# A change to a kernel

A Trainium2 kernel in Tile. Each change is traced through the code before it is run; then its result is given, and at the end why.

## The inputs

From the reference program:

~~~python
kernel_name = 'mk_gnn_preln_d1_gnn_r8_719f78'
~~~

The reference program's inputs, by name, type and shape:

~~~text
x: float32 [12500, 128]
src: int32 [212500]
dst: int32 [212500]
edge_attr_128: float32 [212500, 128]
edge_weight1: float32 [212500, 1]
L0_gnn_Wq: float32 [128, 128]
L0_gnn_bq: float32 [128]
L0_gnn_Wk: float32 [128, 128]
L0_gnn_bk: float32 [128]
L0_gnn_Wv: float32 [128, 128]
L0_gnn_bv: float32 [128]
L0_gnn_Wo: float32 [128, 128]
L0_gnn_bo: float32 [128]
L0_gnn_lam: float32 []
~~~

## The kernel

This version passes the check below. Parts that the changes do not touch are left out, as marked.

~~~python
from contextlib import ExitStack
import concourse.bass as bass
import concourse.tile as tile
from concourse import mybir
from concourse._compat import with_exitstack
F32 = mybir.dt.float32
BF = mybir.dt.bfloat16
I32 = mybir.dt.int32
AF = mybir.ActivationFunctionType
ALU = mybir.AluOpType
AX = mybir.AxisListType
PSUM = bass.MemoryType.PSUM
# ... lines 13 to 20 left out
def general_path(ctx: ExitStack, tc: tile.TileContext, x, src, dst, edge_attr,
                              edge_weight, Wq, bq, Wk, bk, Wv, bv, Wo, bo, lam, out):
    nc = tc.nc
    N, F = x.shape
    E = src.shape[0]
    P = 128
    NH = -(-N // P)
    NREST = N - (NH - 1) * P
    NPART, NFIN = 14, 7
# ... lines 30 to 32 left out
    B = 4
# ... lines 34 to 40 left out
    consts = ctx.enter_context(tc.tile_pool(name="consts", bufs=1))
# ... lines 42 to 45 left out
    jp = consts.tile([P, P], I32, name="jp")
    nc.gpsimd.iota(jp, pattern=[[1, P]], base=0, channel_multiplier=-1)
    ident = consts.tile([P, P], F32, name="ident")
    nc.vector.tensor_scalar(ident, jp, 0.0, None, op0=ALU.is_equal)
# ... lines 50 to 52 left out
    nc.vector.tensor_scalar(ident_hi, ident, float(P), None, op0=ALU.mult)
# ... lines 54 to 58 left out
    nc.gpsimd.iota(slots, pattern=[[1, P]], base=0, channel_multiplier=0,
                   allow_small_or_imprecise_dtypes=True)
# ... lines 61 to 69 left out
    def node_rows(t, lo, hi):
        return t[lo * P:hi * P, :].rearrange("(h p) f -> p h f", p=P)
    nc.vector.memset(x_sb[:, NH - 1, :], 0.0)
    for lo in range(0, NH, NPART):
        hi = min(lo + NPART, NH - 1)
        nc.sync.dma_start(x_sb[:, lo:hi, :], node_rows(x, lo, hi))
# ... lines 76 to 87 left out
    with tc.tile_pool(name="wload", bufs=2) as wload, \
            tc.tile_pool(name="wps", bufs=2, space=PSUM) as wps:
        for w, to in ((Wq, wqv[:, 0, :]), (Wv, wqv[:, 1, :]), (Wk, wk), (Wo, wo)):
# ... lines 91 to 99 left out
    src_i = edges.tile([P, J + 1], I32, name="src_i")
    dst_i = edges.tile([P, J + 1], I32, name="dst_i")
# ... lines 102 to 105 left out
    with tc.tile_pool(name="prep", bufs=1) as prep:
        nc.vector.memset(dst_i[:, J:], 0)
        per_edge(dst, dst_i)
        part = prep.tile([P, J + 1], I32, name="part")
# ... lines 110 to 112 left out
        part = prep.tile([P, J + 1], I32, name="part2")
# ... lines 114 to 116 left out
        weight = prep.tile([P, J + 1], F32, name="weight")
        nc.vector.memset(weight[:, J:], 1.0)
        per_edge(edge_weight.rearrange("e o -> (e o)"), weight)
        lam_sb = prep.tile([P, 1], F32, name="lam_sb")
        nc.sync.dma_start(lam_sb, lam[None, :].to_broadcast([P, 1]))
        nc.gpsimd.tensor_tensor(att, weight, lam_sb.to_broadcast([P, J + 1]), op=ALU.pow)
        blank = prep.tile([P, C * R], F32, name="blank")
# ... lines 124 to 126 left out
    def one_hots(pool, j, nb, p):
        oh_lo = pool.tile([P, B, P], BF, name="oh_lo")
        oh_hi = pool.tile([P, B, NH], BF, name="oh_hi")
        for b in range(nb):
            nc.vector.tensor_scalar(oh_lo[:p, b, :], slots[:p, :], lo_b[:p, j + b:j + b + 1], None,
                                    op0=ALU.is_equal)
            nc.vector.tensor_scalar(oh_hi[:p, b, :], slots[:p, :NH], hi_b[:p, j + b:j + b + 1], None,
                                    op0=ALU.is_equal)
        return oh_lo, oh_hi
    with tc.tile_pool(name="node", bufs=2) as node, \
            tc.tile_pool(name="node_ps", bufs=2, space=PSUM) as node_ps, \
            tc.tile_pool(name="hist", bufs=4) as hist, \
            tc.tile_pool(name="hist_ps", bufs=1, space=PSUM) as hist_ps:
        for lo in range(0, NH, NPART):
            mean = node.tile([P, NPART, 2], F32, name="mean")
            inv = node.tile([P, NPART, 1], F32, name="inv")
            for i in range(NPART):
                stats = node.tile([P, 6], F32, name="stats", bufs=4)
                nc.vector.bn_stats(stats, x_sb[:, lo + i, :])
                nc.vector.bn_aggr(mean[:, i, :], stats)
            nc.scalar.activation(inv, mean[:, :, 1:2], AF.Sqrt, bias=eps)
            nc.vector.reciprocal(inv, inv)
            q_sb = node.tile([P, NPART, F], F32, name="q_sb")
            for i in range(NPART):
                h = node.tile([P, F], F32, name="h", bufs=3)
                nc.vector.tensor_scalar(h, x_sb[:, lo + i, :], mean[:, i, 0:1], inv[:, i, :],
                                        op0=ALU.subtract, op1=ALU.mult)
                h_ps = node_ps.tile([P, P], F32, name="h_ps")
                nc.tensor.transpose(h_ps, h, ident)
                hT = node.tile([P, P], F32, name="hT", bufs=3)
                nc.scalar.activation(hT, h_ps, AF.Relu)
                qv_ps = node_ps.tile([P, 2, F], F32, name="qv_ps")
# ... lines 159 to 176 left out
        before = hist.tile([P, 1], F32, name="before", bufs=1)
        nc.vector.tensor_copy(before, before_ps)
        nc.vector.tensor_scalar(end, upto, before, None, op0=ALU.add)
        nc.vector.tensor_sub(start, end, degree)
    def to_rows(pool, at, shape, name):
        p = shape[0]
        a = pool.tile([P] + shape[1:], I32, name=name + "_a")
        b = pool.tile([P] + shape[1:], I32, name=name + "_b")
        c = pool.tile([P] + shape[1:], I32, name=name + "_c")
        nc.vector.tensor_scalar(a[:p], at, P - 1, 4, op0=ALU.bitwise_and, op1=ALU.logical_shift_left)
        nc.vector.tensor_scalar(b[:p], at, 7, C - 1, op0=ALU.logical_shift_right, op1=ALU.bitwise_and)
        nc.vector.tensor_scalar(c[:p], at, 11, 11, op0=ALU.logical_shift_right,
# ... lines 189 to 192 left out
    with tc.tile_pool(name="work", bufs=3) as work, \
            tc.tile_pool(name="tables", bufs=3) as tables, \
            tc.tile_pool(name="edge_ps", bufs=1, space=PSUM) as edge_ps:
        whole = edge_attr[:J * P, :].rearrange("(p j) f -> p j f", p=P)
        table = start
        for j, nb, p in groups:
# ... lines 199 to 213 left out
            for b in range(nb):
# ... lines 215 to 217 left out
                nc.tensor.matmul(same_ps[:p, b, :p], lo_b[:p, j + b:j + b + 1].to_broadcast([p, p]),
                                 ident_b[:p, :p], start=True, stop=False)
                nc.tensor.matmul(same_ps[:p, b, :p], hi_b[:p, j + b:j + b + 1].to_broadcast([p, p]),
# ... lines 221 to 225 left out
            at = work.tile([P, 2, B], F32, name="at")
            for b in range(nb):
# ... lines 228 to 231 left out
                nc.vector.scalar_tensor_tensor(same[:p, :p], same_ps[:p, b, :p],
                                               dst_f[:p, j + b:j + b + 1], earlier[:p, :p],
                                               op0=ALU.is_equal, op1=ALU.mult,
                                               accum_out=at[:p, 0, b:b + 1])
            for b in range(nb):
                own = work.tile([P, NH], F32, name="own", bufs=2)
                nc.vector.scalar_tensor_tensor(own[:p], slots[:p, :NH], hi_b[:p, j + b:j + b + 1],
                                               first_ps[:p, b, :], op0=ALU.is_equal, op1=ALU.mult,
                                               accum_out=at[:p, 1, b:b + 1])
            place = work.tile([P, B], I32, name="place")
            nc.vector.tensor_add(place[:p, :nb], at[:p, 0, :nb], at[:p, 1, :nb])
# ... lines 243 to 253 left out
            nc.vector.tensor_mul(prod[:p, :nb, 0:2, :], qq[:p, :nb, :, :],
                                 k_ps[:p, :nb, None, :].to_broadcast([p, nb, 2, F]))
# ... lines 256 to 261 left out
            nc.scalar.copy(line[:p, :nb, DST:],
                           dst_f[:p, j:j + nb, None].to_broadcast([p, nb, R - DST]))
# ... lines 264 to 270 left out
    W = 512
    NB = W // P
    lists = ordered.rearrange("(g s e c) r -> s e g (c r)", g=4, s=NS, e=P)
    kept = states.rearrange("(g s e c) r -> s e g c r", g=4, s=NS, e=P)
    with tc.tile_pool(name="scan", bufs=2) as scan, \
            tc.tile_pool(name="scan_ps", bufs=2, space=PSUM) as scan_ps, \
            tc.tile_pool(name="back_ps", bufs=2, space=PSUM) as back_ps:
        last_d, last_m, last_den, last_num = None, None, None, None
        for s in range(NS):
            ls = scan.tile([P, 4, C, R], F32, name="ls", bufs=3)
            nc.sync.dma_start(ls.rearrange("p g c r -> p g (c r)"), lists[s])
            for c0 in range(0, C, NB):
# ... lines 283 to 285 left out
                for to, lo, n in ((logit, 0, R), (weight, ATT, 1), (node_id, DST, 1)):
                    nc.gpsimd.tensor_copy(
                        to.rearrange("p c (g r) -> p g c r", g=4),
                        ls[:, :, c0:c0 + NB, lo:lo + n].to_broadcast([P, 4, NB, R]))
                l_ps = scan_ps.tile([P, W], F32, name="l_ps")
                a_ps = scan_ps.tile([P, W], F32, name="a_ps")
                d_ps = scan_ps.tile([P, W], F32, name="d_ps")
# ... lines 293 to 297 left out
                d = scan.tile([P, W + 1], F32, name="d")
                m = scan.tile([P, W + 1], F32, name="m")
# ... lines 300 to 306 left out
                cut = scan.tile([P, W], F32, name="cut")
                nc.vector.tensor_tensor(cut, d[:, 1:], d[:, :W], op=ALU.not_equal)
                far = scan.tile([P, W], F32, name="far")
                nc.scalar.mul(far, cut, -FAR)
                nc.vector.tensor_tensor_scan(m[:, 1:], far, l_ps, m[:, 0:1], op0=ALU.add, op1=ALU.max)
                fall = scan.tile([P, W], F32, name="fall")
                nc.gpsimd.tensor_tensor(fall, m[:, :W], far, op=ALU.add)
                nc.gpsimd.tensor_tensor(fall, fall, m[:, 1:], op=ALU.subtract)
                keep = scan.tile([P, W], F32, name="keep")
                nc.scalar.activation(keep, fall, AF.Exp, scale=SCALE)
                e = scan.tile([P, W], F32, name="e")
                nc.vector.tensor_sub(e, l_ps, m[:, 1:])
                nc.scalar.activation(e, e, AF.Exp, scale=SCALE)
                ew = scan.tile([P, W], F32, name="ew")
                nc.vector.tensor_mul(ew, e, a_ps)
                den = scan.tile([P, W], F32, name="den")
                num = scan.tile([P, W], F32, name="num")
                nc.vector.tensor_tensor_scan(den, keep, e, 0.0 if last_den is None else last_den,
                                             op0=ALU.mult, op1=ALU.add)
                nc.vector.tensor_tensor_scan(num, keep, ew, 0.0 if last_num is None else last_num,
                                             op0=ALU.mult, op1=ALU.add)
                last_d, last_m = d[:, W:], m[:, W:]
                last_den, last_num = den[:, W - 1:], num[:, W - 1:]
                ts = scan.tile([P, 4, NB, 3, R], F32, name="ts", bufs=3)
                for i, t in enumerate((m[:, 1:], den, num)):
# ... lines 332 to 338 left out
    with tc.tile_pool(name="ends", bufs=1) as ends, \
            tc.tile_pool(name="fin", bufs=2) as fin, \
            tc.tile_pool(name="fin_ps", bufs=2, space=PSUM) as fin_ps:
        valid = ends.tile([P, 4, NH], F32, name="valid")
        pen = ends.tile([P, 4, NH], F32, name="pen")
        spot = ends.tile([P, 4, NH], I32, name="spot")
        some = ends.tile([P, NH], F32, name="some")
        nc.vector.tensor_scalar(some, degree, 0.0, None, op0=ALU.is_gt)
        for g in range(4):
# ... lines 348 to 352 left out
            nc.vector.scalar_tensor_tensor(spot[:, g, :], e_g, -1.0, valid[:, g, :], op0=ALU.add,
                                           op1=ALU.mult)
        nc.vector.tensor_scalar(pen, valid, -1.0, FAR, op0=ALU.add, op1=ALU.mult)
        rows = to_rows(ends, spot, [P, 4, NH], "rows")
        for lo in range(0, NH, NFIN):
# ... lines 358 to 365 left out
            for g in range(4):
                m_g = st[:, :, g, 0:LOG]
                nc.vector.tensor_add(m_g, m_g,
                                     pen[:, g, part, None].to_broadcast([P, NFIN, LOG]))
# ... lines 370 to 374 left out
            for g in range(4):
                w_g = fin.tile([P, NFIN, LOG], F32, name="w_g")
                nc.vector.tensor_sub(w_g, st[:, :, g, 0:LOG], top)
                nc.scalar.activation(w_g, w_g, AF.Exp, scale=SCALE)
# ... lines 379 to 391 left out
            nc.vector.tensor_mul(score, score,
                                 some[:, part, None].to_broadcast([P, NFIN, HEADS]))
            h = fin.tile([P, NFIN, F], F32, name="h")
            nc.vector.tensor_mul(h.rearrange("p n (h d) -> p (n h) d", d=DIM),
                                 v_sb[:, part, :].rearrange("p n (h d) -> p (n h) d", d=DIM),
                                 score.rearrange("p n h -> p (n h)")[:, :, None]
                                 .to_broadcast([P, NFIN * HEADS, DIM]))
            y = fin.tile([P, NFIN, F], F32, name="y")
            for i in range(0, NFIN, B):
# ... lines 401 to 412 left out
                nc.vector.scalar_tensor_tensor(o[:, :nb], o[:, :nb], SLOPE, o[:, :nb], op0=ALU.mult,
                                               op1=ALU.max)
                nc.vector.tensor_add(y[:, i:i + nb], o[:, :nb], x_sb[:, lo + i:lo + i + nb, :])
            hi = min(lo + NFIN, NH - 1)
            nc.sync.dma_start(node_rows(out, lo, hi), y[:, :hi - lo, :])
# ... lines 418 to 420 left out
def ordered_path(ctx: ExitStack, tc: tile.TileContext, flag, x, src, dst, edge_attr, edge_weight,
                 Wq, bq, Wk, bk, Wv, bv, Wo, bo, lam, out):
    nc = tc.nc
    N, F = x.shape
    E = src.shape[0]
    P = 128
    NI = -(-N // P)
    NP = P * NI
    BE, JN = 512, 4
    NB = -(-E // BE)
    S = 5
    T = (NB + S - 1) // S
    G = T - 1
    RB = 4
    RW = NB // RB
    RC = RB * BE
    EL = E - (NB - 1) * BE
    assert S * G + 1 == NB and NB % RB == 0 and EL % JN == 0
    W = 42
    K3 = 3 * W
# ... lines 441 to 443 left out
    NU, CU = NI // 2, 7
    CH = 2 * CU
# ... lines 446 to 454 left out
        of = parts_of(u)
# ... lines 456 to 464 left out
    def pin(inst):
        engine = str(inst.ins.engine)
        if engine in pinned:
            tc.add_manual_dep(inst.ins, pinned[engine], mybir.DependencyInfo(
                mybir.DependencyClass.NoSync, mybir.DependencyReason.DATA), reason="in order")
        pinned[engine] = inst.ins.name
        return inst
    consts = ctx.enter_context(tc.tile_pool(name="consts", bufs=1))
    jp = consts.tile([P, P], I32, name="jp")
    pin(nc.gpsimd.iota(jp, pattern=[[1, P]], base=0, channel_multiplier=-1))
    ident = consts.tile([P, P], F32, name="ident")
    pin(nc.vector.tensor_scalar(ident, jp, 0.0, None, op0=ALU.is_equal))
    eps = consts.tile([P, 1], F32, name="eps")
    pin(nc.vector.memset(eps, EPS))
    root = consts.tile([P, 1], F32, name="root")
    pin(nc.scalar.activation(root, eps, AF.Sqrt))
    third = consts.tile([P, 1], F32, name="third")
    att_t = consts.tile([P, NB, JN], F32, name="att_t")
    threes = att_t.rearrange("p b j -> p (b j)")[:, :W]
    pin(nc.gpsimd.iota(threes, pattern=[[3, W]], base=0, channel_multiplier=-1,
                   allow_small_or_imprecise_dtypes=True))
    nc.vector.tensor_scalar(threes, threes, 0.0, None, op0=ALU.is_le)
    nc.vector.tensor_reduce(third, threes, AX.X, ALU.add)
    before = consts.tile([P, 1], F32, name="before")
    nc.vector.tensor_scalar(before, third, -1.0, None, op0=ALU.mult)
    ones3 = consts.tile([3, P], BF, name="ones3")
    nc.vector.memset(ones3, 1.0)
    wq, wv, wk, wo = [consts.tile([P, F], F32, name=n) for n in ("wq", "wv", "wk", "wo")]
    b3 = consts.tile([3, 3, F], BF, name="b3")
    bv3, bk3, bo3 = [b3[:, i, None, :].to_broadcast([3, JN, F]) for i in range(3)]
    bq_all = consts.tile([P, F], F32, name="bq_all")
    inv = consts.tile([P, NI], F32, name="inv")
    shift = consts.tile([P, NI], F32, name="shift")
    blank = jp.bitcast(F32)[:, :2 * 2 * H3]
    nc.vector.memset(blank, 0.0)
    src_i = consts.tile([P, NB, JN], I32, name="src_i")
    K4 = 1 + S * JN
    shows = consts.tile([K4, JN, S, W], BF, name="shows")
    ends_t = [consts.tile([K4, P], BF, name=f"ends_t{i}") for i in range(2)]
    for to in ends_t:
        nc.vector.memset(to[0:1, :], 1.0)
# ... lines 506 to 512 stand in the diff
    firsts = ends_ab.rearrange("p n i c -> p (n i c)")[:, :FIRST * JN * F].rearrange(
        "p (g j f) -> g p j f", g=FIRST, j=JN)
    end = S * G
    edges = ctx.enter_context(ExitStack())
    gath = edges.enter_context(tc.tile_pool(name="gath", bufs=QQ))
    load = edges.enter_context(tc.tile_pool(name="load", bufs=2))
    def rows_in(to, t, q):
        top, cut = (RW - 1) * RC, 96
        pin(q.dma_start(to[0:cut, :], t[:cut * RC].rearrange("(r c) -> r c", c=RC)))
        pin(q.dma_start(to[cut:RW - 1, :], t[cut * RC:top].rearrange("(r c) -> r c", c=RC)))
        pin(q.dma_start(to[RW - 1:RW, :E - top], t[None, top:E]))
    qqs, st, eas, behind, base_v = {}, {}, {}, {}, {}
    def block_rows(t):
        lo = t if t < G else t - 1
        return lo, slice(0, S * G) if t < G else slice(1, S * G + 1)
    def fetch(t):
        if t >= T:
            return
        at, part = block_rows(t)
        relb = None
        if t < G:
            relb = load.tile([K3, S, BE], BF, name="relb")
            pin(nc.sync.dma_start(relb, rel_d[part].rearrange("(s b) e -> s b e", b=G)
                                  [None, :, at, :].to_broadcast([K3, S, BE])))
        far = load.tile([R, BE + 1], BF, name="far", bufs=4)
        lo = t * BE
        of = bass.AP(far_d.tensor, far_d.offset + lo, [[G * BE, S], [0, H3], [1, BE + 1]])
# ... lines 540 to 544 left out
    def fetch_rows(t, of=range(S)):
# ... lines 546 to 558 left out
    raw = {}
    def gather(g):
        if g < end:
            qq = firsts[g] if g < FIRST else gath.tile([P, JN, F], F32, name="qq")
            s, t = g % S, g // S
            for j in range(JN):
                of, at = (x, raw["i"][t]) if g < RAW else (q_table, src_i)
                rows = pin(nc.gpsimd.indirect_dma_start(
                    out=qq[:, j, :], out_offset=None, in_=of,
                    in_offset=bass.IndirectOffsetOnAxis(
                        ap=at[:, s, j:j + 1] if g < RAW else at[:, s * G + t, j:j + 1], axis=0)))
                if (g - LOOK, j) in behind:
                    tc.add_manual_dep(rows.ins, behind[g - LOOK, j], mybir.DependencyInfo(
                        mybir.DependencyClass.Sync, mybir.DependencyReason.SCHED_ONLY),
                        reason="close behind the products")
            qqs[g] = qq
    few = {}
    def fetch_few():
        few["i"] = consts.tile([EL, 2], I32, name="few_i")
        for i, t in enumerate((src, dst)):
# ... lines 579 to 588 left out
        return t[lo * 2 * P:(lo + n) * 2 * P, :].rearrange("(u p k) c -> p u (k c)", p=P, k=2)
    def nodes_in(to, lo, n, q):
        to = to.rearrange("p (u k) f -> p u (k f)", k=2)
        full = min(lo + n, NU - 1) - lo
        if full < n:
            pin(nc.gpsimd.memset(to[96:, full:, :], 0.0))
            pin(q.dma_start(to[:LAST, full, :],
                            x[(NU - 1) * 2 * P:, :].rearrange("(p k) f -> p (k f)", k=2)))
        pin(q.dma_start(to[:, :full, :], units(x, lo, full, F)))
    with tc.tile_pool(name="prep", bufs=1) as prep, \
            tc.tile_pool(name="node", bufs=2) as node, \
            tc.tile_pool(name="prep_ps", bufs=2, space=PSUM) as prep_ps, \
            tc.tile_pool(name="node_ps", bufs=3, space=PSUM) as node_ps:
        lam_sb = prep.tile([RW, 1], F32, name="lam_sb")
        pin(nc.sync.dma_start(lam_sb, lam[None, :].to_broadcast([RW, 1])))
        w_in = prep.tile([P, 4, F], F32, name="w_in")
        pin(nc.sync.dma_start(w_in[:, 0, :], Wq))
        raw["i"] = []
        for t in range(RT):
            at = prep.tile([P, S, JN], I32, name=f"raw_i{t}")
            pin((nc.sync if t == 0 else nc.scalar).dma_start(
                at, src[:end * BE].rearrange("(s b p j) -> p s b j", s=S, b=G, p=P)[:, :, t, :]))
            raw["i"].append(at)
        tail = E - (RW - 1) * RC
        src_r = prep.tile([RW, RC], I32, name="src_r", tag="step")
# ... lines 614 to 620 stand in the diff
        LOADS = [0, 2, 4] + list(range(CU, NU + 1, CU))
        for lo, hi in zip(LOADS, LOADS[1:]):
            nodes_in(xq[:, 2 * lo:2 * hi, :], lo, hi - lo, nc.sync)
            if lo == 0:
                pin(nc.sync.dma_start(bq_all, bq[None, :].to_broadcast([P, F])))
        rows_in(src_r, src, nc.sync)
        rows_in(weight, edge_weight.rearrange("e o -> (e o)"), nc.sync)
        rows_in(dst_r[:, 1:RC + 1], dst, nc.sync)
        pin(nc.sync.dma_start(dst_r[1:, 0:1], dst[RC - 1:(RW - 1) * RC:RC, None]))
        pin(nc.sync.dma_start(dst_r[:RW - 1, RC + 1:], dst[RC:(RW - 1) * RC + 1:RC, None]))
        b_row = prep.tile([1, 3, F], F32, name="b_row")
        for i, b in enumerate((bv, bk, bo)):
            pin(nc.sync.dma_start(b_row[:, i, :], b[None, :]))
        nc.vector.memset(bases, 0)
        nc.vector.memset(tops, 0)
        nc.vector.memset(heads, N)
        for s in range(S):
            at = s * G * BE
            pin(nc.sync.dma_start(bases[:, :, s:s + 1], dst[None, at:at + G * BE + 1:BE, None]))
            n = min(T, (E - at - HEAD) // BE + 1)
            pin(nc.sync.dma_start(heads[:, :n, s:s + 1],
                                  dst[None, at + HEAD - 1:at + (n - 1) * BE + HEAD:BE, None]))
            n = min(T, (E - at) // BE)
            pin(nc.sync.dma_start(tops[:, :n, s:s + 1],
                                  dst[None, at + BE - 1:at + (n - 1) * BE + BE:BE, None]))
        pin(nc.sync.dma_start(tops[:, T - 1:, S - 1:S], dst[None, E - 1:E, None]))
        for i, w in enumerate((Wv, Wk, Wo)):
            pin(nc.scalar.dma_start(w_in[:, i + 1, :], w))
# ... lines 649 to 666 stand in the diff
                t_ps = prep_ps.tile([P, JN, RW], F32, name="t_ps")
                for j in range(JN):
                    pin(nc.tensor.transpose(t_ps[:, j, :], cols[:, a, j, :], ident[:RW, :RW]))
                pin(nc.vector.tensor_copy(to[:, a:NB:RB, :], t_ps.rearrange("p j r -> p r j")))
        dst_f = dst_r.bitcast(F32)
        src_f = src_r.bitcast(F32)
        rel = dst_f[:, 1:RC + 1]
        got = {}
        def of_tile():
            return prep.tile([P, RC], BF, name="of", tag="of", bufs=2)[:RW]
        def edges_0():
            pin(nc.gpsimd.tensor_copy(src_f, src_r))
            pin(nc.gpsimd.tensor_copy(dst_f, dst_r))
        def edges_1():
            step = got["step"] = prep.tile([RW, RC + 1], F32, name="step", tag="step")
            pin(nc.gpsimd.tensor_sub(step, dst_f[:, 1:], dst_f[:, :RC + 1]))
        def edges_3():
            base_c = prep.tile([RW, RB], F32, name="base_c")
            pin(nc.vector.tensor_copy(base_c, dst_f[:, 1:RC + 1:BE]))
            rel_b = got["rel_b"] = of_tile().rearrange("r (a e) -> r a e", a=RB)
            for a in range(RB):
                pin(nc.vector.tensor_scalar(
                    rel_b[:, a].rearrange("r (j p) -> r j p", j=JN),
                    rel[:, a * BE:(a + 1) * BE].rearrange("r (p j) -> r j p", j=JN),
                    base_c[:, a:a + 1], 1.0, op0=ALU.subtract, op1=ALU.add))
        def cuts():
            of = got["cuts"] = of_tile()
            pin(nc.scalar.activation(of, got["step"][:, :RC], AF.Copy, scale=-FAR))
        def edges_4():
            pin(nc.sync.dma_start(far_d[:NB * BE].rearrange("(r c) -> r c", c=RC), got["cuts"]))
            pin(nc.sync.dma_start(far_d[None, NB * BE:], got["cuts"][0:1, 0:JN]))
            pin(nc.sync.dma_start(rel_d.rearrange("(r a) e -> r a e", a=RB), got["rel_b"]))
        def edges_5():
            bad = got["bad"] = prep.tile([RW, 1], F32, name="bad")
            pin(nc.vector.tensor_reduce(bad, got["step"][:, :RC], AX.X, ALU.min))
        def turn_w(i, to):
            w_ps = prep_ps.tile([P, F], F32, name="t_ps")
            pin(nc.tensor.transpose(w_ps, w_in[:, i, :], ident))
            pin(nc.scalar.copy(to, w_ps))
        def turn_ws():
            for i, to in ((1, wv), (2, wk), (3, wo)):
# ... lines 708 to 714 stand in the diff
            pin(nc.vector.tensor_sub(terms[:, 2], rest, terms[:, 1]))
            for i in range(3):
                pin(nc.sync.dma_start(b3[i:i + 1], terms[:, i]))
        def statistics(rows, *to):
            n = len(rows)
# ... lines 720 to 725 stand in the diff
            pin(nc.vector.tensor_sub(apart, stats[:, :, 1], stats[:, :, 4]))
            pin(nc.vector.tensor_add(sq, stats[:, :, 2], stats[:, :, 5]))
            pin(nc.vector.scalar_tensor_tensor(apart, apart, F / 4.0, apart, op0=ALU.mult,
# ... lines 729 to 736 stand in the diff
        hTs = {}
        def tiles_of(g):
            return range(g * JN, min(NI, (g + 1) * JN))
        def rectify(g):
            for i in tiles_of(g):
                pin(nc.scalar.activation(xq[:, i, :], xq[:, i, :], AF.Relu, bias=shift[:, i:i + 1],
                                         scale=inv[:, i:i + 1]))
        def turn_h(g):
            n = len(tiles_of(g))
            h_ps = node_ps.tile([P, JN, P], F32, name="h_ps")
            for b, i in enumerate(tiles_of(g)):
                pin(nc.tensor.transpose(h_ps[:, b, :], xq[:, i, :], ident))
            hT = hTs[g] = node.tile([P, JN, P], F32, name="hT", bufs=2)
            pin(nc.scalar.copy(hT[:, :n], h_ps[:, :n]))
        def nodes_q(g):
            n = len(tiles_of(g))
            q_ps = node_ps.tile([P, JN, F], F32, name="q_ps")
            for b in range(n):
                pin(nc.tensor.matmul(q_ps[:, b, :], hTs[g][:, b, :], wq, start=(b == 0),
                                     stop=(b == n - 1)))
            q = xq[:, g * JN:g * JN + n, :]
            pin(nc.vector.tensor_add(q, q_ps[:, :n], bq_all[:, None, :].to_broadcast([P, n, F])))
            pin(nc.sync.dma_start(units(q_table, g * 2, n // 2, F),
                                  q.rearrange("p (u k) f -> p u (k f)", k=2)))
            del hTs[g]
        q3s = {}
        def terms_q(g):
            if g < GN:
                n = len(tiles_of(g))
                q = xq[:, g * JN:g * JN + n, :]
                q3 = (node.tile([P, JN, 3, F], BF, name="q3", bufs=1) if g % 4 == 3 else
                      prep.tile([P, JN, 3, F], BF, name="q3w", tag="weight") if g % 4 == 0 else
                      prep.tile([P, JN, 3, F], BF, name="q3o", tag="of", bufs=2))
                q3 = q3s[g] = q3[:, :n]
                pin(nc.scalar.copy(q3[:, :, 0, :], q))
                pin(nc.vector.tensor_sub(q, q, q3[:, :, 0, :]))
            if g > 0:
                n = len(tiles_of(g - 1))
                q = xq[:, (g - 1) * JN:(g - 1) * JN + n, :]
                q3 = q3s.pop(g - 1)
                pin(nc.scalar.copy(q3[:, :, 1, :], q))
                pin(nc.vector.tensor_sub(q3[:, :, 2, :], q, q3[:, :, 1, :]))
                lo = (g - 1) * JN * P
                pin(nc.sync.dma_start(
                    q3_table[3 * lo:3 * (lo + n * P), :].rearrange("(u p k) f -> p u (k f)", p=P, k=6),
# ... lines 782 to 830 stand in the diff
            if 0 <= g + 1 < GN:
# ... lines 832 to 868 stand in the diff
                edges_5()
        bad = got["bad"]
        found = prep.tile([1, 8], F32, name="found")
        bad_ps = prep_ps.tile([1, P], F32, name="t_ps")
        pin(nc.tensor.transpose(bad_ps[:, :RW], bad, ident[:RW, :RW]))
        nc.vector.tensor_reduce(found[:, 0:1], bad_ps[:, :RW], AX.X, ALU.min)
        nc.vector.tensor_scalar(found[:, 0:1], found[:, 0:1], 0.0, None, op0=ALU.is_lt)
        base_f = prep.tile([1, T, S], F32, name="base_f", tag="terms")
        pin(nc.vector.tensor_copy(base_f, bases))
        top_f = tops.bitcast(F32)
        pin(nc.vector.tensor_copy(top_f, tops))
        head_f = heads.bitcast(F32)
        pin(nc.vector.tensor_copy(head_f, heads))
        nc.vector.tensor_sub(head_f[:, 1:], head_f[:, 1:], top_f[:, :T - 1])
        nc.vector.tensor_reduce(found[:, 6:7], head_f[:, 1:].rearrange("o t s -> o (t s)"), AX.X, ALU.min)
        nc.vector.tensor_scalar(found[:, 6:7], found[:, 6:7], 0.5, None, op0=ALU.is_lt)
        nc.vector.tensor_sub(top_f, top_f, base_f)
        nc.vector.tensor_reduce(found[:, 1:2], top_f.rearrange("o t s -> o (t s)"), AX.X, ALU.max)
        nc.vector.tensor_scalar(found[:, 1:2], found[:, 1:2], float(W) - 0.5, None, op0=ALU.is_gt)
        halo = prep.tile([1, 8], F32, name="halo")
        nc.vector.tensor_tensor(halo[:, 1:S], base_f[:, 0, 1:S], base_f[:, 1, 1:S], op=ALU.is_equal)
        nc.vector.tensor_reduce(found[:, 2:3], halo[:, 1:S], AX.X, ALU.max)
        nc.vector.tensor_sub(halo[:, 0:S - 2], base_f[:, 1, 2:S], base_f[:, 0, 1:S - 1])
        nc.vector.tensor_scalar(halo[:, 0:S - 2], halo[:, 0:S - 2], float(W) - 0.5, None, op0=ALU.is_lt)
        nc.vector.tensor_reduce(found[:, 3:4], halo[:, 0:S - 2], AX.X, ALU.max)
        far = top_f
        nc.vector.tensor_sub(far, base_f, got["due"])
# ... lines 896 to 903 left out
        to = to.rearrange("p k f -> p (k f)")
# ... lines 905 to 918 left out
    class Nodes:
# ... lines 920 to 923 left out
        def load_x(self, to=None):
            self.x = fin.tile([P, JN, F], F32, name="x_in", bufs=5) if to is None else to
            for i, u in enumerate(self.of):
                unit_in(self.x[:, 2 * i:2 * i + 2, :], u)
        def load_sums(self, to=None, more=None):
            self.ab = fin.tile([P, JN, 2, 2 * H3], F32, name="ab", bufs=3) if to is None else to
            for i, u in enumerate(self.of):
                both = slice(2 * i, 2 * i + 2)
# ... lines 932 to 934 left out
                pin(nc.sync.dma_start(self.ab[:, both].rearrange("p k i c -> p k (i c)"), rows(of[0])))
                if len(of) > 1:
                    pin(nc.scalar.dma_start(more[:, both].rearrange("p k i c -> p k (i c)"), rows(of[1])))
        def normalize(self, lo, hi):
            if lo == 0 and self.h is None:
                self.h = fin.tile([P, JN, F], F32, name="h", bufs=4)
            for b in range(lo, min(hi, self.n)):
                n = 2 * self.of[b // 2] + b % 2
                pin(nc.scalar.activation(self.h[:, b, :], self.x[:, b, :], AF.Relu,
                                         bias=shift[:, n:n + 1], scale=inv[:, n:n + 1]))
# ... lines 945 to 962 left out
        def weigh(self, to):
            pin(nc.vector.tensor_mul(
# ... lines 965 to 967 left out
                .to_broadcast([P, self.n * HEADS, DIM])))
        def project_o(self, to):
# ... lines 970 to 973 left out
            pin(nc.scalar.activation(o, to[:, :n], AF.Copy, scale=SLOPE))
# ... lines 975 to 979 left out
        def store(self):
            for i, u in enumerate(self.of):
# ... lines 982 to 988 left out
    for t in range(0, T - 1, 2):
        if len(todo) > 1 and todo[1][0] <= t:
            pairs[t] = Nodes([todo.pop(0)[1], todo.pop(0)[1]])
    rest = [u for _, u in todo] + [u for u in range(NU) if stored_at(u) is None]
    rest = [Nodes(rest[i:i + 2]) for i in range(0, len(rest), 2)]
    with tc.tile_pool(name="work", bufs=2) as work, \
            tc.tile_pool(name="scan", bufs=2) as scan, \
            tc.tile_pool(name="ps", bufs=1, space=PSUM) as ps:
        ks, eTs, qds, q_ps, ohs, lTs = {}, {}, {}, {}, {}, {}
        def one_hots(g):
            if g < end:
# ... lines 1000 to 1002 left out
                pin(nc.scalar.activation(oh, d, AF.Relu, bias=1.0, scale=-1.0))
# ... lines 1004 to 1017 left out
        def spread_q(g):
            s, d = g % S, st[g // S]
            qd_ps = q_ps[g] = ps.tile([P, JN, F], F32, name="qd_ps", bufs=2)
# ... lines 1021 to 1026 left out
        def logits(g):
# ... lines 1028 to 1032 left out
            pin(nc.vector.tensor_mul(prod[:, :, 1, :], qqs[g], q_ps[g]))
            pin(nc.vector.tensor_mul(prod[:, :, 0, :], qqs[g], ks[g]))
# ... lines 1035 to 1037 left out
            del ks[g], qds[g], q_ps[g], qqs[g]
        last = {}
        assert len(rest) <= REST
        for i in range(2):
            ends_t.append(scan.tile([K4, P], BF, name=f"ends_t{i + 2}", bufs=1))
# ... lines 1043 to 1077 left out
        def scan_on(t):
# ... lines 1079 to 1081 left out
            pin(nc.vector.tensor_tensor_scan(u[:, :n], d["far"][:, :n], d["l"] if t < G else l_end,
                                             last.get("u", -FAR), op0=ALU.add, op1=ALU.max))
# ... lines 1084 to 1104 left out
        def powers(t):
# ... lines 1106 to 1108 left out
            if t < G:
                e = back[:, :, :, 0, :]
                pin(nc.vector.tensor_sub(e, lTs[t], mT))
                pin(nc.scalar.activation(e, e, AF.Exp, scale=SCALE))
                del lTs[t]
            else:
                n = HEAD // JN
                pin(nc.scalar.activation(back[:n, :, :, 0, :], mT[:n], AF.Exp, scale=-SCALE))
        def weigh_powers(t):
            at, part = block_rows(t)
            att = att_t[:, part, :].rearrange("p (s b) j -> p j s b", b=G)[:, :, :, at:at + 1]
            back = st[t]["back"]
            n = P if t < G else HEAD // JN
            pin(nc.vector.tensor_mul(back[:n, :, :, 1, :], back[:n, :, :, 0, :],
                                     att[:n].to_broadcast([n, JN, S, H3])))
        def select(t):
            at, part = block_rows(t)
            ends = ends_t[t % 2 if t < G - 1 else t - G + 3]
            pin(nc.sync.dma_start(ends[1:, :], rel_d[part].rearrange("(s b) (j p) -> s b j p", b=G, j=JN)
                                  [:, at, :, :]))
        def show_ends(t):
            sel = st[t]["sel"] = work.tile([P, JN, S, W], F32, name="sel", bufs=3)
            for i in range(0, JN, 2):
                d = small([P, 2, S, W], "d_ps")
                pin(nc.tensor.matmul(d.rearrange("p j s w -> p (j s w)"), ends_t[t % 2 if t < G - 1 else t - G + 3],
                                     shows[:, i:i + 2].rearrange("k j s w -> k (j s w)"),
                                     start=True, stop=True))
                pin(nc.scalar.activation(sel[:, i:i + 2], d, AF.Abs))
            pin(nc.scalar.activation(sel, sel, AF.Relu, bias=1.0, scale=-1.0))
        trios = [(0, (0, 1, 2)), (S - 3, (1, 2))]
        def to_rows(t):
            d = st[t]
            n = P if t < G else HEAD // JN
            w_ps = small([3 * W, 2, 3, 2 * H3], "w_ps")
            for i, (lo, _) in enumerate(trios):
# ... lines 1144 to 1148 left out
            rows = work.tile([3 * W, 2, 3, 2 * H3], F32, name="rows")
            pin(nc.scalar.copy(rows, w_ps))
            d["rows"] = rows
        def put_rows(t, of=range(S)):
            for i, (lo, own) in enumerate(trios):
                for k in own:
# ... lines 1155 to 1158 left out
                    upto = 1 if t == T - 1 and s < S - 1 else W
                    pin(nc.sync.dma_start(
                        sums[s][first:NP][bass.ds(base_v[t][s], upto - first), t % 2, :],
                        st[t]["rows"][k * W + first:k * W + upto, i, k, :]))
# ... lines 1163 to 1167 left out
        def nodes_before(t, s):
            new, old = pairs.get(t - t % 2), pairs.get(t - t % 2 - 2)
            if new and t % 2 == 1 and s == 4:
                new.project_v(small([P, JN, F], "node_ps"))
            if old and t % 2 == 0 and s == 4:
                old.project_o(small([P, JN, F], "node_ps"))
        def nodes_between(t, s):
            new, old = pairs.get(t - t % 2), pairs.get(t - t % 2 - 2)
# ... lines 1176 to 1185 left out
            if new and not even and s == 1:
                new.turn(small([P, JN, P], "node_ps"))
            if new and not even and s == 4:
                new.weigh(new.held)
            if old and even and s == (1 if t < T else 2):
                old.turn(small([P, JN, P], "node_ps"))
# ... lines 1192 to 1196 left out
        assert len(rest) <= len(starts)
# ... lines 1198 to 1200 left out
        def begin_rest(at):
            if at in turned:
                late.update(zip(turned[at], halves(len(turned[at]))))
            for r, (of, begin) in enumerate(zip(rest, starts)):
                if at == begin:
                    to, of.h = halves()
                    of.load_x(to)
                if at == begin + 2:
                    of.normalize(0, 4)
                if at == begin + 3:
                    of.hT = late[r]
                    of.turn(small([P, JN, P], "node_ps"))
            if at == DRAIN - 1:
                for of in rest:
# ... lines 1215 to 1234 left out
        for g in range(end):
            s, t = g % S, g // S
            nodes_before(t, s)
            if g >= FIRST:
                gather(g + LOOK)
# ... lines 1240 to 1281 left out
            begin_rest(g - (end - DRAIN))
            if g < S:
                of = [u for u in range(NU) if g in parts_of(u)]
                pin(nc.scalar.dma_start(
                    sums[g][of[0] * UN:(of[0] + len(of)) * UN].rearrange(
                        "(n p) i c -> p n (i c)", p=P),
                    blank[:, None, :].to_broadcast([P, 2 * len(of), 2 * 2 * H3])))
# ... lines 1289 to 1293 left out
        last_pair.turn(small([P, JN, P], "node_ps"))
        scan_on(G - 1)
        hold(rest[0], "eT_ps")
# ... lines 1297 to 1312 left out
        for r, of in enumerate(rest):
            of.load_sums(ends_ab[:, r * JN:r * JN + of.n], of.more)
        for r, name in ((1, "k_ps"), (2, "qd_ps"), (3, "qd_ps"), (4, "k_ps")):
            hold(rest[r], name)
        last_pair.turn(small([P, JN, P], "node_ps"))
        last_pair.project_o(small([P, JN, F], "node_ps"))
        last_pair.add_x(nc.vector)
        last_pair.store()
        ab = ends_ab[:, :sum(of.n for of in rest)]
        for r, of in enumerate(rest):
# ... lines 1323 to 1325 left out
        score = scan.tile([P, len(rest) * JN, HEADS], F32, name="end_score", bufs=1)
        scores_of(ab, score[:, :ab.shape[1]])
        for r, of in enumerate(rest):
            of.score = score[:, r * JN:(r + 1) * JN]
        for r in range(len(rest) + 2):
            if r < len(rest):
                rest[r].weigh(rest[r].held)
            if 0 <= r - 1 < len(rest):
                rest[r - 1].turn(small([P, JN, P], "node_ps"))
            if 0 <= r - 2:
                rest[r - 2].project_o(small([P, JN, F], "node_ps"))
                rest[r - 2].add_x(nc.vector)
                rest[r - 2].store()
@with_exitstack
def kernel_body(ctx: ExitStack, tc: tile.TileContext, x, src, dst, edge_attr,
                              edge_weight, Wq, bq, Wk, bk, Wv, bv, Wo, bo, lam, out):
    nc = tc.nc
    given = (x, src, dst, edge_attr, edge_weight, Wq, bq, Wk, bk, Wv, bv, Wo, bo, lam, out)
    flags = ctx.enter_context(tc.tile_pool(name="flags", bufs=1))
    flag = flags.tile([1, 1], I32, name="flag")
# ... lines 1346 to 1349 left out
_INS = ['x', 'src', 'dst', 'edge_attr_128', 'edge_weight1', 'L0_gnn_Wq', 'L0_gnn_bq', 'L0_gnn_Wk',
        'L0_gnn_bk', 'L0_gnn_Wv', 'L0_gnn_bv', 'L0_gnn_Wo', 'L0_gnn_bo', 'L0_gnn_lam']
_OUTS = [((12500, 128), 'float32')]
def kernel(**inputs):
# ... lines 1354 to 1360 left out
    for name in _INS:
        a = _np.ascontiguousarray(inputs[name])
        arrays[f"in_{name}_dram"] = a
        args.append(nc.dram_tensor(f"in_{name}_dram", a.shape, _mybir.dt.from_np(a.dtype), kind="ExternalInput").ap())
    for i, (shape, dtype) in enumerate(_OUTS):
        dt = _mybir.dt.from_np(_np.dtype(dtype))
        args.append(nc.dram_tensor(f"out_{i}_dram", shape, dt, kind="ExternalOutput").ap())
# ... lines 1368 to 1370 left out
    got = tuple(r.results[0][f"out_{i}_dram"] for i in range(len(_OUTS)))
    return got[0]
~~~

## The check

Each version is built for the chip and then run in the instruction-level simulator with its race detector on. The run must end, and the outputs must be finite and agree with the reference within bounds. A version can fail by a data race, a semaphore race, a deadlock, NaN or inf, wrong values, a read of memory that it has not written, or a refusal by the build. The simulator fills memory that was never written with NaN and refuses most reads of bytes that still belong to an earlier tile. Tile gives a tile its slot at its first write; tiles of one tag take their slots in the order in which the code first writes them, while other ready work may be reordered; a deadlock over slots is found when the kernel is built.

## Change 1, to the kernel above

~~~diff
--- before.py
+++ after.py
@@ -506,7 +506,7 @@
     bases = consts.tile([1, T, S], I32, name="bases")
     tops = consts.tile([1, T, S], I32, name="tops")
     heads = consts.tile([1, T, S], I32, name="heads")
-    LOOK, QQ, RAW, DRAIN = 18, 20, 12, 12
+    LOOK, QQ, RAW, DRAIN = 18, 20, 10, 12
     FIRST, REST = 3, 5
     AHEAD, RT = LOOK + FIRST, -(-RAW // S)
     ends_ab = consts.tile([P, REST * JN, 2, 2 * H3], F32, name="ends_ab")
@@ -614,7 +614,7 @@
         pin(nc.gpsimd.memset(src_r[96:, tail:], 0))
         weight = prep.tile([RW, RC], F32, name="weight", tag="weight")
         pin(nc.gpsimd.memset(weight[96:, tail:], 1.0))
-        dst_r = prep.tile([RW, RC + 2], I32, name="dst_r")
+        dst_r = prep.tile([RW, RC + 2], I32, name="dst_r", tag="dst")
         pin(nc.gpsimd.memset(dst_r[96:, tail:], N))
         pin(nc.gpsimd.memset(dst_r[:, 0:1], -1))
         xq = prep.tile([P, NI, F], F32, name="xq")
@@ -649,18 +649,21 @@
         lam_v = nc.values_load(lam_sb[0:1, 0:1].bitcast(I32))
         with tc.If(lam_v != 0x3F800000):
             nc.gpsimd.tensor_tensor(weight, weight, lam_sb.to_broadcast([RW, RC]), op=ALU.pow)
-        def show():
-            of = prep.tile([K4, JN, S, W], F32, name="of_f", tag="of", bufs=2)
-            pin(nc.gpsimd.iota(of, pattern=[[1, JN], [JN, S], [0, W]], base=1, channel_multiplier=-1,
-                               allow_small_or_imprecise_dtypes=True))
-            pin(nc.vector.tensor_scalar(shows, of, 0.0, -1.0, op0=ALU.is_equal, op1=ALU.mult))
-            pin(nc.gpsimd.iota(of[0:1], pattern=[[0, JN], [0, S], [1, W]], base=1, channel_multiplier=0,
-                               allow_small_or_imprecise_dtypes=True))
-            pin(nc.vector.tensor_copy(shows[0:1], of[0:1]))
         def when():
             due = got["due"] = prep.tile([1, T, S], F32, name="due", tag="due")
             pin(nc.gpsimd.iota(due, pattern=[[RATE, T], [START, S]], base=0, channel_multiplier=0,
                                allow_small_or_imprecise_dtypes=True))
+        def show_places():
+            both = prep.tile([K4, 2, JN, S, W], F32, name="of_f", tag="dst")
+            of = [both[:, 0], both[0:1, 1]]
+            pin(nc.gpsimd.iota(of[0], pattern=[[1, JN], [JN, S], [0, W]], base=1,
+                               channel_multiplier=-1, allow_small_or_imprecise_dtypes=True))
+            pin(nc.gpsimd.iota(of[1], pattern=[[0, JN], [0, S], [1, W]], base=1,
+                               channel_multiplier=0, allow_small_or_imprecise_dtypes=True))
+            return of
+        def show(of):
+            pin(nc.vector.tensor_scalar(shows, of[0], 0.0, -1.0, op0=ALU.is_equal, op1=ALU.mult))
+            pin(nc.vector.tensor_copy(shows[0:1], of[1]))
         def turn_edges(of, to, which=range(RB)):
             cols = of.rearrange("r (a p j) -> r a j p", a=RB, j=JN)
             for a in which:
@@ -708,7 +711,7 @@
                 turn_w(i, to)
         def biases():
             terms = prep.tile([1, 3, 3, F], BF, name="terms", tag="terms")
-            rest = prep.tile([1, 3, F], F32, name="rest", tag="due")
+            rest = prep.tile([1, 3, F], F32, name="rest", tag="dst")
             pin(nc.vector.tensor_copy(terms[:, 0], b_row))
             pin(nc.vector.tensor_sub(rest, b_row, terms[:, 0]))
             pin(nc.vector.tensor_copy(terms[:, 1], rest))
@@ -720,6 +723,8 @@
             stats = node.tile([P, CH, 6], F32, name="stats", bufs=1)[:, :n]
             for i, row in enumerate(rows):
                 pin(nc.vector.bn_stats(stats[:, i, :], row))
+            return sum_up(stats, n, *to)
+        def sum_up(stats, n, *to):
             sums3 = node.tile([P, 3, CH], F32, name="sums3", bufs=4)[:, :, :n]
             total, apart, sq = sums3[:, 0], sums3[:, 1], sums3[:, 2]
             pin(nc.vector.tensor_add(total, stats[:, :, 1], stats[:, :, 4]))
@@ -729,8 +734,10 @@
                                                op1=ALU.mult))
             pin(nc.vector.tensor_add(sq, sq, apart))
             return *to, total, sq
-        def scale(of, by, total, sq):
+        def root_of(of, by, total, sq):
             pin(nc.scalar.activation(of, sq, AF.Sqrt, bias=eps, scale=1.0 / F))
+            return of, by, total
+        def invert(of, by, total):
             pin(nc.vector.reciprocal(of, of))
             pin(nc.vector.scalar_tensor_tensor(by, total, -0.5, of, op0=ALU.mult, op1=ALU.mult))
         GN = -(-NI // JN)
@@ -782,49 +789,72 @@
                     q3.rearrange("p (u k) t f -> p u (k t f)", k=2)))
         raw["inv"] = [prep.tile([P, S, JN], F32, name=f"raw_inv{t}") for t in range(RT)]
         raw["shift"] = [prep.tile([P, S, JN], F32, name=f"raw_shift{t}") for t in range(RT)]
-        def raw_measure(lo, hi):
-            t = lo // S
-            of, by = [raw[k][t].rearrange("p s j -> p (s j)")[:, (lo - t * S) * JN:(hi - t * S) * JN]
-                      for k in ("inv", "shift")]
-            return statistics([qqs[g][:, j, :] for g in range(lo, hi) for j in range(JN)], of, by)
-        def raw_turn(g):
+        now = {}
+        def raw_measure(lo, hi, g):
+            if g == lo:
+                now["stats"] = node.tile([P, CH, 6], F32, name="stats", bufs=1)
+            for j in range(JN):
+                pin(nc.vector.bn_stats(now["stats"][:, (g - lo) * JN + j, :], qqs[g][:, j, :]))
+            if g == hi - 1:
+                t, n = lo // S, (hi - lo) * JN
+                of, by = [raw[k][t].rearrange("p s j -> p (s j)")
+                          [:, (lo - t * S) * JN:(lo - t * S) * JN + n] for k in ("inv", "shift")]
+                now["sum"] = sum_up(now["stats"][:, :n], n, of, by)
+        def raw_root():
+            now["root"] = root_of(*now.pop("sum"))
+        def raw_invert():
+            invert(*now.pop("root"))
+        def raw_rectify(g):
             s, t = g % S, g // S
             for j in range(JN):
                 row = qqs[g][:, j, :]
                 pin(nc.scalar.activation(row, row, AF.Relu, bias=raw["shift"][t][:, s, j:j + 1],
                                          scale=raw["inv"][t][:, s, j:j + 1]))
+        def raw_turn(g):
             h_ps = node_ps.tile([P, JN, P], F32, name="h_ps")
             for j in range(JN):
                 pin(nc.tensor.transpose(h_ps[:, j, :], qqs[g][:, j, :], ident))
             hT = raw["hT"] = node.tile([P, JN, P], F32, name="hT", bufs=2)
             pin(nc.scalar.copy(hT, h_ps))
-        def raw_q(g):
-            q_ps = node_ps.tile([P, JN, F], F32, name="q_ps")
+        def raw_product(g):
+            q_ps = raw["q"] = node_ps.tile([P, JN, F], F32, name="q_ps")
             for j in range(JN):
                 pin(nc.tensor.matmul(q_ps[:, j, :], raw["hT"][:, j, :], wq, start=(j == 0),
                                      stop=(j == JN - 1)))
-            pin(nc.vector.tensor_add(qqs[g], q_ps, bq_all[:, None, :].to_broadcast([P, JN, F])))
+        def raw_add(g):
+            pin(nc.vector.tensor_add(qqs[g], raw["q"], bq_all[:, None, :].to_broadcast([P, JN, F])))
         def turn_src(a):
             turn_edges(src_f, src_i, [a])
         def turn_att(a):
             turn_edges(weight, att_t, [a])
-        side = {0: [edges_0], 4: [turn_ws], 6: [biases], 9: [(turn_att, 0)], 10: [(turn_att, 1)],
-                11: [(turn_att, 2)], 12: [(turn_att, 3)], 13: [(turn_src, 0)], 14: [(turn_src, 1)],
-                15: [(turn_src, 2)], 16: [(turn_src, 3), edges_1, when], 17: [show], 18: [edges_3]}
-        begun = {-2: range(0, 5), 0: range(5, 10), 17: range(10, RAW)}
+        side = {4: [turn_ws], 5: [edges_0], 10: [(turn_src, 0)], 11: [(turn_src, 1)],
+                12: [(turn_src, 2)], 13: [(turn_src, 3), edges_1],
+                14: [(turn_att, 0)], 15: [(turn_att, 1)], 16: [(turn_att, 2)], 17: [(turn_att, 3)],
+                18: [(raw_measure, 0, 3, 0)], 19: [(raw_measure, 0, 3, 1), edges_3],
+                20: [(raw_measure, 0, 3, 2), raw_root],
+                21: [raw_invert, (raw_measure, 3, 5, 3)], 22: [(raw_measure, 3, 5, 4), raw_root],
+                23: [raw_invert]}
+        begun = {-2: range(0, 7), 5: range(7, 9), 13: range(9, RAW)}
         turn_w(0, wq)
         parts = [(2 * lo, 2 * hi) for lo, hi in zip(LOADS, LOADS[1:])]
+        at = parts.index((CH, 2 * CH))
+        parts[at:at + 1] = [(CH, 20), (20, 2 * CH)]
         measured = []
         def measure(upto):
             while parts and parts[0][0] < (upto + 1) * JN:
                 lo, hi = parts.pop(0)
                 measured.append((lo, statistics([xq[:, i, :] for i in range(lo, hi)],
                                                 inv[:, lo:hi], shift[:, lo:hi])))
+        rooted = []
+        def settle():
+            while rooted:
+                invert(*rooted.pop(0))
         def ready(upto):
             while measured and measured[0][0] < (upto + 1) * JN:
-                scale(*measured.pop(0)[1])
+                rooted.append(root_of(*measured.pop(0)[1]))
         measure(1)
         ready(1)
+        settle()
         for g in range(-2, GN):
             if g + 2 < GN:
                 rectify(g + 2)
@@ -832,37 +862,42 @@
                 turn_h(g + 1)
             if g >= 0:
                 nodes_q(g)
+            settle()
             ready(g + 4)
             measure(g + 6 + min(max(g, 0), 6))
             if g == -2:
                 for of in begun[g]:
                     gather(of)
             for of in side.get(g, []):
-                of[0](of[1]) if isinstance(of, tuple) else of()
+                of[0](*of[1:]) if isinstance(of, tuple) else of()
             if g >= 0:
                 for of in begun.get(g, []):
                     gather(of)
             if g == 9:
                 fetch_edges(0)
                 fetch_few()
+        when()
+        iotas = show_places()
         cuts()
         for g in range(RAW, AHEAD):
             gather(g)
         gather_few()
         edges_4()
-        waiting = []
-        raws = {2 * lo: (lo, min(lo + n, RAW)) for t in range(RT)
-                for lo, n in ((t * S, 3), (t * S + 3, 2)) if lo < RAW}
+        raws = {2: [(raw_measure, 5, 8, 5)], 3: [(raw_measure, 5, 8, 6)],
+                5: [(raw_measure, 5, 8, 7)], 6: [raw_root], 7: [raw_invert],
+                9: [(raw_measure, 8, 10, 8)], 11: [(raw_measure, 8, 10, 9)], 12: [raw_root],
+                13: [raw_invert]}
+        for g in range(RAW):
+            for k, f in enumerate((raw_rectify, raw_turn, raw_product, raw_add)):
+                raws.setdefault(2 * g + k, []).append((f, g))
         for g in range(GN + 1):
             terms_q(g)
-            if g in raws:
-                waiting.append(raw_measure(*raws[g]))
-            if g - 1 in raws:
-                scale(*waiting.pop(0))
-            if g % 2 == 1 and g // 2 < RAW:
-                raw_turn(g // 2)
-            if g % 2 == 0 and 0 < g // 2 <= RAW:
-                raw_q(g // 2 - 1)
+            for of in raws.get(g, []):
+                of[0](*of[1:]) if isinstance(of, tuple) else of()
+            if g == 4:
+                show(iotas)
+            if g == 10:
+                biases()
             if g == 3:
                 fetch(0)
             if g == 2:
~~~

### Trace

1. The diff, hunk by hunk.
   - `RAW` 12 → 10, so `RT` = 2 (two `raw_i`, `raw_inv`, `raw_shift` tiles).
   - `dst_r` gets tag "dst" (prep, bufs=1).
   - `show` is split into `show_places` (gpsimd iotas into `both`, tag "dst") and `show(of)` (vector, `shows`).
   - `rest` in `biases` moves from tag "due" to "dst".
   - `statistics` is split, with `sum_up` holding the `sums3` part.
   - `scale` is split into `root_of` (ScalarE sqrt into `of`) and `invert` (VectorE reciprocal, then `by`).
   - The raw helpers are split and share `now`; `side` and `begun` are rescheduled; part (14,28) is cut in two; `rooted` and `settle()` are added.
   - In the node loop, `settle()` stands after `nodes_q` and before `ready`.
   - After it come `when()`, `show_places()`, the new `raws` table, and `show` at g=4 and `biases` at g=10.

2. Constants. `_OUTS` gives N = 12500, so NI = 98, NU = 49, JN = 4, GN = 25. CU = 7 gives LOADS = 0,2,4,7,14,21,28,35,42,49. `CH` = 14.

3. Raw indices with RAW = 10. Gathers -2: 0..6, 5: 7 and 8, 13: 9; then `range(RAW, AHEAD)` takes 10..20 and the main loop continues at g=3 with 21. For g ≤ 9, t = g // 5 ≤ 1, inside the two `raw_i` tiles. No gap or overlap.

4. Tag "dst", one slot. `dst_r` is 2050·4 = 8200 bytes, `both` is 2·4·5·42·4 = 6720, `rest` is 1536, so the slot does not grow. Does a reader of `dst_r` come after `both`? Its readers are `edges_0` (g=5), `edges_1` (g=13) and `edges_3` (g=19), all before `show_places()`. `both` is read by `show` at g=4 of the second loop, before `biases` writes `rest` at g=10. The order of first writes is consistent, so this closes.

5. Tag "step": `src_r` is last read by `(turn_src, 3)` at 13, listed before `edges_1`, which writes `step`. Tag "weight": last read by `turn_att` at 17, before `q3w`. Tag "due" now holds only `due`, kept until the late `tensor_sub(far, base_f, got["due"])`. Tag "terms": `biases` runs before `base_f`. Tag "of": `rel_b`, `cuts`, then q3 tiles in two slots. All close.

6. Iota operands: `both[:, 0]` is [K4,JN,S,W], the same shape as `shows`; `both[0:1, 1]` matches `shows[0:1]` and starts at partition 0. Both halves are written by gpsimd in SBUF before the vector reads. Legal.

7. Could "stats" with bufs=1 deadlock, since `raw_measure` keeps one tile over several trips? A `statistics` call between g=18 and g=20 would need the slot while later pinned `bn_stats` still write it. `measure(g + 12)` reaches the last part, lo = 84, when 4(g+13) > 84, so at g=9. None is left at 18. The sets 0..2, 3..4, 5..7 and 8..9 run one after another. Column counts are 12, 8, 12 and 8 against 14. This closes.

8. Does "sums3" with bufs=4 run out now that `invert` is delayed? Call the parts p0(0,4), p1(4,8), p2(8,14), p3(14,20), p4(20,28), p5(28,42), p6(42,56), p7(56,70), p8(70,84), p9(84,98). Held together: p2,p3,p4 at g=-1; p5,p6 at g=2; p6,p7,p8 at g=6; p7,p8,p9 at g=9. At most three, so no slot cycle.

9. Is `inv`/`shift` complete before each `rectify`? The writers are `root_of` (`of`, the square root) and `invert` (`of` reciprocal, and the only printed write of `by`, that is `shift[:, lo:hi]`). Before the loop, `measure(1)` takes lo < 8: p0 and p1. `ready(1)` and `settle()` finish them: columns 0..7.
   - g=-2: `rectify(0)` reads columns 0..3, fine. `settle()` has nothing. `ready(2)` finds `measured` empty. `measure(4)` takes lo < 20: p2 and p3.
   - g=-1: `rectify(1)` reads 4..7, fine. `settle()` has nothing. `ready(3)` takes lo < 16: `root_of` for p2 and p3, appended to `rooted`. `measure(5)` takes p4.
   - g=0: the first statement is `rectify(2)`, tiles 8..11, with `bias=shift[:, i:i + 1], scale=inv[:, i:i + 1]`. Only afterwards does `settle()` call `invert` for p2.

10. Does anything else write `shift[:, 8:12]` earlier? `shift` is a `consts` tile without a memset in the printed lines, and the raw path writes `raw_shift`. Old `scale` did root, reciprocal and shift together at g=-1, one trip ahead of the reader. Now the read stands before the write in program order, so the dependency tracking makes `invert` wait for the read instead of the reverse. A semaphore makes this order firm; it does not repair it. `shift` columns 8..11 are unwritten, and `inv` there holds the square root.

11. Later trips, for scope. At g=1 `rectify(3)` reads 12..15: p2 and p3 were settled at g=0, fine. p4 (lo=20) is rooted at g=1, settled at g=2, first read by `rectify(5)` at g=3. p5 (lo=28) is rooted at g=3, settled at g=4, read at g=5. p9 (lo=84) is rooted at g=17, settled at 18, read by `rectify(21)` at 19. The fault is confined to g=0, tiles 8..11.

12. Raw stage order. In `side`, sum and root at 20, invert at 21; sum and root at 22, invert at 23. In `raws`, `raw_rectify(5)` is at g=10 after the invert at 7, and `raw_rectify(8)` at 16 after the invert at 13. `raw["hT"]` and `raw["q"]` are taken one trip later, each before the next g replaces it. These close.

13. Weighing. Tags, slots and the raw pipeline hold. The read of `shift[:, 8:12]` ahead of its only printed writer is certain on every schedule, because program order fixes it. It comes early in the ordered path's preparation, before any output. The bytes would be NaN fill, so NaN would also follow, but the first thing met should be the read of unwritten memory.

Verdict before the run: it reads memory that it has not written, or goes out of bounds (chance of passing: 5 in 100).

### Result

The version read memory that it had not written, or went out of bounds.

~~~text
RuntimeError: Attempt to read data for sbuf tensor shift_97 (id: 22) accessed memory that's uninitialized
~~~

## Trying a fix

Step 9 found this: `shift_97` is the tile `shift`, which `rectify(2)` reads at g=0 before `settle()` reaches the part (8, 14). A repair has to run `invert` ahead of every `rectify`; putting `settle()` first in the trip does so and keeps the split.

~~~diff
--- before.py
+++ after.py
@@ -857,4 +857,5 @@
         settle()
         for g in range(-2, GN):
+            settle()
             if g + 2 < GN:
                 rectify(g + 2)
@@ -863,5 +864,4 @@
             if g >= 0:
                 nodes_q(g)
-            settle()
             ready(g + 4)
             measure(g + 6 + min(max(g, 0), 6))
~~~

The parts rooted at g=-1, (8, 14) and (14, 20), are now inverted at the top of g=0, before `rectify(2)`. Every later part is rooted at least one trip before its first reader, so the same order holds there. No tile is added, and the `sums3` tiles end their use no later. What remains is a second fault in the moved raw stages or in `biases` at g=10, whose readers partly stand in left-out lines. Chance of passing: 84 in 100.

The patched version passed the check.

The run confirms that the read of `shift` is gone and that no second fault shows in the simulator; the patched version was not run on a chip. The patch cures the fault and keeps the split and its delay. It gives up the `tensor_add` of `nodes_q` between root and `invert`. Another place to mend (not run) is before the loop: `measure(2)` and `ready(2)`, followed by the `settle()` already there.

## Why change 1 failed

The rule comes from the message and the code: a read needs an earlier write in program order, and Tile's dependencies follow that order, so a later write waits for the read and cannot feed it. The old `scale` did root, reciprocal and shift together at g=-1, which protected the same `rectify`.

A chip would be harmed too (not run): the bias would be whatever SBUF held, and `scale` would be the square root instead of its reciprocal.

The trace in hindsight. The forecast was right. Step 9 decided it by running g=-2, -1 and 0 by hand, and step 10, which rested on printed lines only, showed that no other printed line writes `shift[:, 8:12]` and that dependency tracking keeps the wrong order. The pass of the patched version agrees with steps 4 to 8, 11 and 12, which found no fault in the tags, slots or raw pipeline.

To carry over. When one helper is split into a root stage and a deferred inverse, list for each part the trip and the place within the trip of the final write and of the first read, most of all for the first trips, where the lead is shortest.
